# A change to a kernel

A Trainium2 kernel in raw Bass. Each change is traced through the code before it is run; then its result is given, and at the end why.

## The inputs

From the reference program:

~~~python
kernel_name = 'mk_vit_tower_cls_d4_tok_img512_r4_323f3f'
~~~

The reference program's inputs, by name, type and shape:

~~~text
x: float32 [8, 1, 128, 128]
cls_tok: float32 [1, 1, 128]
L0_tok_W1_w: float32 [128, 256]
L0_tok_W1_b: float32 [128]
L0_tok_W1_sw: float32 [128, 256]
L0_tok_W1_sb: float32 [128]
L0_tok_W2_w: float32 [128, 256]
L0_tok_W2_b: float32 [128]
L0_tok_W2_sw: float32 [128, 256]
L0_tok_W2_sb: float32 [128]
L0_tok_W3_w: float32 [128, 128]
L0_tok_W3_b: float32 [128]
L0_tok_eps_in1: float32 [256]
L0_tok_eps_out1: float32 [128]
L0_tok_eps_in2: float32 [256]
L0_tok_eps_out2: float32 [128]
L0_attn_delta_w: float32 [128, 128]
L0_attn_qkv_w: float32 [128, 128]
L0_attn_g1: float32 [16]
L0_attn_g2: float32 [16]
L0_attn_g3: float32 [16]
L0_ffn_g1: float32 [128, 8]
L0_ffn_g2: float32 [8, 128, 8]
L0_ffn_W1: float32 [8, 8, 128, 256]
L0_ffn_b1: float32 [8, 8, 256]
L0_ffn_W2: float32 [8, 8, 256, 128]
L0_ffn_b2: float32 [8, 8, 128]
L1_attn_q_w: float32 [128, 128]
L1_attn_q_b: float32 [128]
L1_attn_q_g: float32 [128]
L1_attn_q_be: float32 [128]
L1_attn_q_m: float32 [128]
L1_attn_q_v: float32 [128]
L1_attn_k_w: float32 [128, 128]
L1_attn_k_b: float32 [128]
L1_attn_k_g: float32 [128]
L1_attn_k_be: float32 [128]
L1_attn_k_m: float32 [128]
L1_attn_k_v: float32 [128]
L1_attn_v_w: float32 [128, 128]
L1_attn_v_b: float32 [128]
L1_attn_v_g: float32 [128]
L1_attn_v_be: float32 [128]
L1_attn_v_m: float32 [128]
L1_attn_v_v: float32 [128]
L1_attn_p_w: float32 [128, 128]
L1_attn_p_b: float32 [128]
L1_attn_p_g: float32 [128]
L1_attn_p_be: float32 [128]
L1_attn_p_m: float32 [128]
L1_attn_p_v: float32 [128]
L1_attn_f1_w: float32 [512, 128]
L1_attn_f1_b: float32 [512]
L1_attn_f1_g: float32 [512]
L1_attn_f1_be: float32 [512]
L1_attn_f1_m: float32 [512]
L1_attn_f1_v: float32 [512]
L1_attn_f2_w: float32 [128, 512]
L1_attn_f2_b: float32 [128]
L1_attn_f2_g: float32 [128]
L1_attn_f2_be: float32 [128]
L1_attn_f2_m: float32 [128]
L1_attn_f2_v: float32 [128]
L1_ffn_W1: float32 [8, 128, 256]
L1_ffn_b1: float32 [8, 256]
L1_ffn_W2: float32 [8, 256, 128]
L1_ffn_b2: float32 [8, 128]
L1_ffn_Wg: float32 [128, 8]
L1_ffn_bg: float32 [8]
L2_attn_W_qkv: float32 [384, 128]
L2_attn_b_qkv: float32 [384]
L2_attn_W_out: float32 [128, 128]
L2_attn_b_out: float32 [128]
L2_ffn_ln_g: float32 [128]
L2_ffn_ln_b: float32 [128]
L2_ffn_w_r: float32 [8, 128]
L2_ffn_b_r: float32 [8]
L2_ffn_W1: float32 [8, 128, 512]
L2_ffn_b1: float32 [8, 512]
L2_ffn_W2: float32 [8, 512, 128]
L2_ffn_b2: float32 [8, 128]
L3_attn_W_qkv: float32 [128, 384]
L3_attn_b_qkv: float32 [384]
L3_attn_W_out: float32 [128, 128]
L3_attn_b_out: float32 [128]
L3_attn_decay_logits: float32 [8]
L3_attn_ln_g: float32 [128]
L3_attn_ln_b: float32 [128]
L3_ffn_gate_w: float32 [16, 128]
L3_ffn_expert_bias: float32 [16]
L3_ffn_shared_gate_up: float32 [256, 128]
L3_ffn_shared_down: float32 [128, 128]
L3_ffn_expert_gate_up: float32 [16, 256, 128]
L3_ffn_expert_down: float32 [16, 128, 128]
~~~

## The kernel

This version passes the check below. Parts that the changes do not touch are left out, as marked.

~~~python
from contextlib import ExitStack
import concourse.bass as bass
import numpy as np
from concourse import mybir
F32 = mybir.dt.float32
BF16 = mybir.dt.bfloat16
ALU = mybir.AluOpType
ACT = mybir.ActivationFunctionType
AX = mybir.AxisListType.X
D = 128
B = 8
PATCH = 16
SIDE = 128 // PATCH
NPATCH = SIDE * SIDE
T = NPATCH + 1
N = B * T
HALF = N // 2
HB = B // 2
H = 8
HD = D // H
VW = HD + 1
TT = 104
NT = N // TT
BANK = 512
PARTS = 32
NFF1 = 512 // D
CONST_BLOCKS = [
# ... lines 28 to 30 left out
CONST_AT = {}
# ... lines 32 to 35 left out
CONST_W = _at
BN_STAGES = ["q", "k", "v", "p", "f2"]
COLS = (["ei1a", "ei1b", "ei2a", "ei2b", "eo1", "eo2", "b1", "b2", "sb1", "sb2", "b3", "cls", "g1", "g2", "g3"]
        + [f"bn_{p}_{s}" for p in "bgemv" for s in BN_STAGES + ["f1_0", "f1_1", "f1_2", "f1_3"]]
        + ["l2bq", "l2bk", "l2bv", "l2bo", "l2g", "l2b", "l3bq", "l3bk", "l3bv", "l3bo", "l3dl", "l3g", "l3b"])
COL = {name: i for i, name in enumerate(COLS)}
NBN = len(BN_STAGES) + 4
MATS = (["w1a", "w1b", "w2a", "w2b", "s1a", "s1b", "s2a", "s2b", "w3", "a0qT", "a0dT", "a0q", "a0d",
         "a1q", "a1k", "a1v", "a1p"] + [f"a1f1_{c}" for c in range(NFF1)] + [f"a1f2_{c}" for c in range(NFF1)]
        + ["a2q", "a2k", "a2v", "a2o", "a3q", "a3k", "a3v", "a3o"])
MAT = {name: i for i, name in enumerate(MATS)}
MATS_FIRST = MAT["a1q"]
ROUTE_W = [72, 8, 8, 16]
ROUTE_AT = [0, 72, 80, 88]
ROUTES = sum(ROUTE_W)
class Moe:
    def __init__(self, layer, experts, hidden, unroll, gated):
        self.layer, self.E, self.U, self.gated = layer, experts, unroll, gated
        self.cols = 3 * hidden if gated else 2 * hidden + hidden // D
        self.I = experts // unroll
        self.C = hidden // D
        self.S = 2 * self.C
        self.groups = max(1, experts // PARTS)
    def expert(self, i, u):
        if self.groups == 1:
            return i * self.U + u, 0, i * self.U + u
        g, r = u % self.groups, i * (self.U // self.groups) + u // self.groups
        return r + g * PARTS, g, r
MOES = [Moe(0, 64, 256, 4, False), Moe(1, 8, 256, 2, False), Moe(2, 8, 512, 2, False), Moe(3, 16, 128, 2, True)]
def tower(nc, patches, consts, sel_d, cols_d, mats_d, route_d, rows_eo, bias_rows,
          w_moe, b2_moe, out):
    ctx = ExitStack()
    with ctx:
        def sb(name, shape, dt=F32):
            return ctx.enter_context(nc.sbuf_tensor(name, shape, dt))
        def sem(name):
            return ctx.enter_context(nc.semaphore(name))
        cst = sb("cst", [D, CONST_W])
        def const(name, k=None, w=None):
            at, width = CONST_AT[name]
            if k is not None:
                at, width = at + k * w, w
            return cst[:, at:at + width]
# ... lines 79 to 86 left out
        xn = sb("xn", [D, N])
        hx = sb("hx", [D, N])
# ... lines 89 to 92 left out
        qm = sb("qm", [D, H, N])
        vtok = sb("vtok", [T, B, H, VW])
        vtok2 = sb("vtok2", [T, 2, H, HD])
        ea = sb("ea", [T, 2, H, T])
        eb = sb("eb", [T, 2, H, T])
        eat = sb("eat", [T, 2, H, T])
        sm = sb("sm", [T, 2, 6, H])
        ytok = sb("ytok", [T, B, D])
        ktok = sb("ktok", [T, B, D])
        vtok1 = sb("vtok1", [T, B, D])
        kv = sb("kv", [D, B, D])
        h1 = sb("h1", [D, NFF1, N])
        sums = sb("sums", [D, 8, B])
        decay = sb("decay", [D, 2, T])
        bnst = sb("bnst", [D, 3, NBN])
        bns = sb("bns", [D, NBN])
        bnb = sb("bnb", [D, NBN])
        small = sb("small", [D, 16])
        nz = sb("nz", [D, 3, 6 + 2 * D])
        g1m = sb("g1m", [D, H])
        NLMAX = NT * 72
# ... lines 114 to 122 left out
        ab = sb("ab", [D, 4, HALF])
        tb = sb("tb", [D, 2, HALF])
        gb = sb("gb", [D, 4, HALF])
        vs = sb("vs", [D, 2, N])
        identb = sb("identb", [D, D], BF16)
        aff = sb("aff", [TT, NT * 16])
        w_sb = [sb(f"w{m.layer}_sb", [D, m.U, m.cols]) for m in MOES]
        ws_sb = sb("ws_sb", [D, 384])
        b2_sb = [sb(f"b2_{m.layer}", [m.E, D]) for m in MOES[:3]]
        ps = ctx.enter_context(nc.psum_tensor("ps", [D, 8, BANK], F32))
        def psb(bank):
            return ps[:, bank, :].bitcast(BF16)
        def pair(k, rows=D):
            return ps[0:rows, 2 * k:2 * k + 2, 0:HALF]
        def two(ap):
            return ap.rearrange("p (a n) -> p a n", a=2)
        def img(ap):
            return ap.rearrange("p (b t) -> p b t", b=B)
        names = """ld_const ld_sel ld_col ld_mat0 ld_mat1 ld_route ld_patch ld_eo ld_bias ld_shared
        dve_chain
        noise_abs noise_root wn_ready emb_g emb_clamped emb_e emb_x emb_proj h_ready
        ln_centred ln_squared ln_var ln_log ln_rstd ln_out ln_post pool_ready identb_ready
        a0_w a0_wsum a0_sq a0_ms a0_log a0_rinv a0_q a0_vF a0_vT a0_vtok a0_scores a0_ea_in a0_eb_in a0_ea a0_eb a0_eT a0_eat a0_v2
        a0_y a0_ytok a0_yT a0_yF a0_out
        bn_std bn_ready a1_qkv a1_v a1_tr a1_tok a1_kv a1_kvm a1_o a1_orelu a1_p a1_prelu a1_x1
        a1_f1 a1_h1 a1_f2 a1_y
        a2_qkv a2_in a2_prod a2_io a2_prod2 a2_hats a2_sig a2_einp a2_e a2_ks a2_qk a2_A a2_vw a2_vs a2_vse a2_t a2_acc a2_r a2_out
        a3_qkv a3_v a3_lam a3_lnlam a3_dec a3_min a3_exp a3_qk a3_vT a3_vtok a3_scores a3_att a3_y a3_ytok a3_yT a3_yF a3_out a3_z
        stored""".split()
        S = {n: sem(n) for n in names}
        rt = {n: sem(f"route_{n}") for n in ("logits", "aff", "d", "e", "parts", "gT", "ready", "shared_h", "shared_a", "shared_g")}
        RT_E = {0: 1, 2: 2, 3: 2}
        RT_T = {0: 2, 1: 4, 2: 6, 3: 7}
        RT_READY = {0: 3, 1: 5, 2: 7, 3: 8}
        moe_done = sem("moe_done")
        mo = [{n: sem(f"m{m}_{n}") for n in ("cb_done", "cb_ready", "h_ready", "a_ready", "g_ready", "g_used")}
              for m in range(4)]
        mo[3]["t_ready"] = sem("m3_t_ready")
        w_loaded = [[sem(f"w{m.layer}_loaded{u}") for u in range(m.U)] for m in MOES]
        def wait(eng, s, value):
            if isinstance(value, int) and value <= 0:
                return
            eng.wait_ge(s, value)
        block = ctx.enter_context(nc.Block())
        def mat(name):
            return mats[:, MAT[name], :]
        def c_(name):
            return col[:, COL[name]:COL[name] + 1]
        @block.sync
        def _(sp):
            sp.dma_start(col[:, :], cols_d).then_inc(S["ld_col"], 16)
            sp.dma_start(eo_rows[:, :, :], rows_eo.rearrange("(o a) n -> o a n", o=1).broadcast_to([D, 2, D])).then_inc(S["ld_eo"], 16)
            sp.dma_start(mats[:, 0:MATS_FIRST, :], mats_d[:, 0:MATS_FIRST, :]).then_inc(S["ld_mat0"], 16)
            sp.dma_start(xp[:, :, :], patches).then_inc(S["ld_patch"], 16)
            sp.dma_start(cst[:, :], consts).then_inc(S["ld_const"], 16)
            sp.dma_start(route_w[:, :], route_d).then_inc(S["ld_route"], 16)
            sp.dma_start(sel[:, :], sel_d).then_inc(S["ld_sel"], 16)
            for m in range(3):
                sp.dma_start(b2_sb[m][:, :], b2_moe[m]).then_inc(S["ld_bias"], 16)
            sp.dma_start(bias_bc[:, :], bias_rows.rearrange("(o n) -> o n", o=1).broadcast_to([D, 32])).then_inc(S["ld_bias"], 16)
            sp.dma_start(mats[:, MATS_FIRST:, :], mats_d[:, MATS_FIRST:, :]).then_inc(S["ld_mat1"], 16)
            for m in MOES:
                L = m.layer
                def load(i, u):
                    e, _, _ = m.expert(i, u)
                    if m.gated:
                        e = e + 1
                    wait(sp, mo[L]["g_used"], ((i - 1) * m.U + u + 1) * m.S)
                    src = w_moe[L][e] if isinstance(e, int) else w_moe[L][bass.ds(e, 1)].rearrange("o p n -> p (o n)")
                    sp.dma_start(w_sb[L][:, u, :], src).then_inc(w_loaded[L][u], 16)
                if m.gated:
                    sp.dma_start(ws_sb[:, :], w_moe[L][0]).then_inc(S["ld_shared"], 16)
                for u in range(m.U):
                    load(0, u)
                with sp.Fori(1, m.I) as i:
                    for u in range(m.U):
                        load(i, u)
            sp.wait_ge(S["h_ready"], 20)
            sp.dma_start(out, h[:, :]).then_inc(S["stored"], 16)
            sp.wait_ge(S["stored"], 16)
        @block.tensor
        def _(pe):
            def mm(o, lhsT, rhs, start=True, stop=True, **kw):
                return nc.tensor.matmul(o, lhsT, rhs, start=start, stop=stop, **kw)
            def full(k, lhsT, src, start=True, stop=True):
                for a in range(2):
                    last = mm(ps[:, 2 * k + a, 0:HALF], lhsT, src[:, a * HALF:(a + 1) * HALF], start, stop)
                return last
            def halves(k, lhsT, src, ready):
                for a in range(2):
                    mm(ps[:, 2 * k + a, 0:HALF], lhsT, src[:, a * HALF:(a + 1) * HALF]).then_inc(ready, 1)
            def ln(k, src):
                for a in range(2):
                    mm(ps[:, a, 0:HALF], const("centre"), src[:, a * HALF:(a + 1) * HALF]).then_inc(S["ln_centred"], 1)
                for a in range(2):
                    pe.wait_ge(S["ln_squared"], 2 * k + a + 1)
                    mm(ps[:, 2 + a, 0:HALF], const("mean"), sq[:, a * HALF:(a + 1) * HALF]).then_inc(S["ln_var"], 1)
            pe.wait_ge(S["ld_patch"], 16)
            for l in range(2):
# ... lines 222 to 225 left out
            pe.wait_ge(S["emb_x"], 1)
            mm(ps[:, 2, :], mat("w3"), t[4][:, 0:BANK]).then_inc(S["emb_proj"], 1)
            pe.wait_ge(S["ld_const"], 16)
            pe.wait_ge(S["h_ready"], 2)
            ln(0, h)
            pe.wait_ge(S["ln_out"], 2)
            pe.wait_ge(S["a0_wsum"], 1)
            halves(2, mat("a0qT"), xn, S["a0_w"])
            for a in range(2):
                pe.wait_ge(S["a0_sq"], a + 1)
                mm(ps[:, 2 + a, 0:HALF], const("blk_mean"), sq[:, a * HALF:(a + 1) * HALF]).then_inc(S["a0_ms"], 1)
            def to_tokens(src, banks, ready):
                for b in range(B):
                    last = nc.tensor.transpose(ps[0:T, banks + b // HB, (b % HB) * D:(b % HB + 1) * D],
                                               src[:, b * T:(b + 1) * T], const("ident"))
                last.then_inc(ready, 1)
# ... lines 242 to 244 left out
            def scores_ij(b):
                for hh in range(H):
                    last = mm(ps[0:T, hh // 4, (hh % 4) * T:(hh % 4 + 1) * T],
                              qm[:, hh, b * T:(b + 1) * T], t[1][:, b * T:(b + 1) * T])
                last.then_inc(S["a0_scores"], 1)
            def scores_ji(b, k, ready):
                for a in range(2):
                    last = mm(ps[0:T, 2 * k + a, 0:HALF].rearrange("p (h t) -> p h t", h=4), t[1][:, b * T:(b + 1) * T],
                              qm[:, 4 * a:4 * a + 4, b * T:(b + 1) * T])
                last.then_inc(ready, 1)
# ... lines 255 to 257 left out
            for b in range(B):
# ... lines 259 to 263 left out
                pe.wait_ge(S["a0_ea"], b + 1)
                wait(pe, S["a0_eat"], b)
                for hh in range(H):
                    last = nc.tensor.transpose(ps[0:T, 4 + hh // 4, (hh % 4) * T:(hh % 4 + 1) * T],
# ... lines 268 to 270 left out
                pe.wait_ge(S["a0_v2"], b + 1)
                wait(pe, S["a0_ytok"], b - 1)
                for hh in range(H):
                    mm(ps[0:T, 6 + b % 2, hh * VW:(hh + 1) * VW], eat[:, b % 2, hh, :], vtok[:, b, hh, :])
# ... lines 275 to 278 left out
            def to_features(done, ready):
                for b in range(B):
                    pe.wait_ge(done, b + 1)
                    last = nc.tensor.transpose(ps[:, b // HB, (b % HB) * T:(b % HB + 1) * T], ytok[:, b, :],
                                               const("ident")[0:T, 0:T])
                last.then_inc(ready, 1)
            to_features(S["a0_ytok"], S["a0_yT"])
            pe.wait_ge(S["a0_yF"], 1)
            halves(1, mat("a0q"), t[3], S["a0_out"])
            def route(m, src, res_src):
                if m.layer == 0:
                    pe.wait_ge(S["identb_ready"], 1)
                w, at = ROUTE_W[m.layer], ROUTE_AT[m.layer]
                for k in range(NT):
                    last = mm(ps[0:TT, 0, k * w:(k + 1) * w], src[:, k * TT:(k + 1) * TT], route_w[:, at:at + w])
                last.then_inc(rt["logits"], 1)
                open_sum(m, src, res_src)
                pe.wait_ge(rt["parts"], m.layer + 1)
                for g in range(m.groups):
                    for k in range(NT):
                        last = nc.tensor.transpose(psb(4 + g)[:, k * TT:(k + 1) * TT],
                                                   parts[:, k, g, :, :].rearrange("p a b -> p (a b)"), identb[0:TT, 0:TT])
                last.then_inc(rt["gT"], 1)
                if not m.gated:
                    for k in range(NT):
                        last = nc.tensor.transpose(ps[0:m.E, 2 + k // 4, (k % 4) * TT:(k % 4 + 1) * TT],
                                                   gates[:, k, 0:m.E], const("ident")[0:TT, 0:TT])
                    last.then_inc(rt["gT"], 1)
            def experts(m, src):
                L, X = m.layer, mo[m.layer]
                W = w_sb[L]
                def broadcast(i, u):
                    _, g, r = m.expert(i, u)
                    n = i * m.U + u
                    wait(pe, X["cb_ready"], n)
                    for a in range(2):
                        last = mm(ps[:, 4 + a, 0:HALF], sel[:, bass.ds(r * D, D)], stack[:, g, a * HALF:(a + 1) * HALF])
                    last.then_inc(X["cb_done"], 1)
                def first(i, u, s):
                    k = (i * m.U + u) * m.S + s
                    c, a = s // 2, s % 2
                    src_a = src[:, a * HALF:(a + 1) * HALF]
                    if s == 0:
                        pe.wait_ge(w_loaded[L][u], (i + 1) * 16)
                        broadcast(i, u)
                    if m.gated:
                        wait(pe, X["a_ready"], k - 1)
                        wait(pe, X["t_ready"], k - 1)
                        for j in range(2):
                            last = mm(ps[:, 2 * a + j, 0:HALF], W[:, u, j * D:(j + 1) * D], src_a)
                    else:
                        wait(pe, X["a_ready"], k - 3)
                        last = mm(ps[:, s % 4, 0:HALF], W[:, u, c * D:(c + 1) * D], src_a)
                    last.then_inc(X["h_ready"], 1)
                def second(i, u, s, final):
                    k = (i * m.U + u) * m.S + s
                    c, a = s // 2, s % 2
                    at = 2 * D if m.gated else (m.C + c) * D
                    pe.wait_ge(X["g_ready"], k + 1)
                    mm(ps[:, 6 + a, 0:HALF], W[:, u, at:at + D], gb[:, s % 4, :], False, final and m.gated).then_inc(X["g_used"], 1)
                AHEAD = 1 if m.gated else 2
                def body(i, final):
                    for u in range(m.U):
                        for s in range(m.S):
                            n = u * m.S + s + AHEAD
                            if n < m.U * m.S:
                                first(i, n // m.S, n % m.S)
                            elif not final:
                                first(i + 1, 0, n - m.U * m.S)
                            second(i, u, s, final and u == m.U - 1 and s >= m.S - 2)
                pe.wait_ge(rt["ready"], RT_READY[L])
                if L == 0:
                    pe.wait_ge(S["ld_sel"], 16)
                for s in range(AHEAD):
                    first(0, 0, s)
                body(0, False)
                with pe.Fori(1, m.I - 1) as i:
                    body(i, False)
                body(m.I - 1, True)
                if not m.gated:
                    if L == 0:
                        pe.wait_ge(S["ld_bias"], 4 * 16)
                    for a in range(2):
                        mm(ps[:, 6 + a, 0:HALF], b2_sb[L][:, :], gT[0:m.E, a * HALF:(a + 1) * HALF],
                           False, True).then_inc(moe_done, 1)
            def open_sum(m, src, res_src):
                full(3, const("ident"), res_src, True, False)
                if m.gated:
                    pe.wait_ge(S["ld_shared"], 16)
                    for a in range(2):
                        for j in range(2):
                            last = mm(ps[:, 2 + 2 * a + j, 0:HALF], ws_sb[:, j * D:(j + 1) * D], src[:, a * HALF:(a + 1) * HALF])
                        last.then_inc(rt["shared_h"], 1)
                    for a in range(2):
                        pe.wait_ge(rt["shared_g"], a + 1)
                        mm(ps[:, 6 + a, 0:HALF], ws_sb[:, 2 * D:3 * D], gb[:, a, :], False, False).then_inc(rt["shared_h"], 1)
            pe.wait_ge(S["h_ready"], 4)
            ln(1, h)
            pe.wait_ge(S["ln_out"], 4)
            pe.wait_ge(S["ld_route"], 16)
            route(MOES[0], xn, h)
            experts(MOES[0], xn)
            pe.wait_ge(S["h_ready"], 6)
            ln(2, h)
            pe.wait_ge(S["ln_out"], 6)
            pe.wait_ge(S["ld_mat1"], 16)
            for k, name in enumerate(("a1q", "a1k", "a1v")):
                full((0, 1, 2)[k], mat(name), xn).then_inc(S["a1_qkv"], 1)
            pe.wait_ge(S["a1_v"], 1)
            to_tokens(t[1], 0, S["a1_tr"])
# ... lines 389 to 407 left out
            last.then_inc(S["a1_f2"], 1)
            pe.wait_ge(S["h_ready"], 8)
            ln(3, h)
            pe.wait_ge(S["ln_out"], 8)
            route(MOES[1], xn, h)
            experts(MOES[1], xn)
            pe.wait_ge(S["h_ready"], 10)
            ln(4, h)
            pe.wait_ge(S["ln_out"], 10)
            for k, name in enumerate(("a2q", "a2k", "a2v")):
                full(k, mat(name), xn).then_inc(S["a2_qkv"], 1)
# ... lines 419 to 428 left out
            for dlt in range(H):
                if dlt:
                    P = const("perm", dlt - 1, D)
# ... lines 432 to 478 left out
        def _(act):
            def fn(o, i, f, **kw):
                return nc.scalar.activation(o, i, f, **kw)
            eps_ln = const("eps")[:, 0:1]
            eps_rms = const("eps")[:, 1:2]
            def half(ap, a):
                return ap[:, a * HALF:(a + 1) * HALF]
            def ln(k):
                for a in range(2):
                    act.wait_ge(S["ln_centred"], 2 * k + a + 1)
                    fn(half(sq, a), ps[:, a, 0:HALF], ACT.Square).then_inc(S["ln_squared"], 1)
                for a in range(2):
                    act.wait_ge(S["ln_var"], 2 * k + a + 1)
                    fn(half(lnv, a), ps[:, 2 + a, 0:HALF], ACT.Ln, bias=eps_ln).then_inc(S["ln_log"], 1)
                for a in range(2):
                    act.wait_ge(S["ln_log"], 2 * k + a + 1)
                    fn(half(rstd, a), half(lnv, a), ACT.Exp, scale=-0.5).then_inc(S["ln_rstd"], 1)
            act.wait_ge(S["ld_col"], 16)
            act.wait_ge(S["ld_eo"], 16)
# ... lines 498 to 524 left out
            for b in range(B):
# ... lines 526 to 529 left out
                act.wait_ge(S["a0_eT"], b + 1)
                wait(act, S["a0_y"], b - 1)
                fn(eat[:, b % 2].rearrange("p (a h) n -> p a (h n)", a=2), pair(2, T), ACT.Copy).then_inc(S["a0_eat"], 1)
            act.wait_ge(S["a0_yT"], 1)
            fn(two(t[3][:, :]), pair(0), ACT.Copy).then_inc(S["a0_yF"], 1)
            def route(m):
                R = rt
                if m.gated:
                    act.wait_ge(R["logits"], m.layer + 1)
                    fn(aff[:, :], ps[0:TT, 0, 0:NT * m.E], ACT.Sigmoid).then_inc(R["aff"], 1)
                    for a in range(2):
                        act.wait_ge(R["shared_h"], a + 1)
                        fn(ab[:, a, :], ps[:, 2 + 2 * a, 0:HALF], ACT.Silu).then_inc(R["shared_a"], 1)
                    return
                if m.layer != 1:
                    act.wait_ge(R["d"], RT_E[m.layer])
                    n = NT * 9 if m.layer == 0 else NT
                    fn(r_s[:, 4, 0:n], r_s[:, 3, 0:n], ACT.Exp).then_inc(R["e"], 1)
                act.wait_ge(R["gT"], RT_T[m.layer])
                fn(gT[0:m.E, 0:4 * TT], ps[0:m.E, 2, 0:4 * TT], ACT.Copy)
                fn(gT[0:m.E, 4 * TT:N], ps[0:m.E, 3, 0:N - 4 * TT], ACT.Copy).then_inc(R["ready"], 1)
            def experts(m, func):
                L, X = m.layer, mo[m.layer]
                def body(i):
                    for u in range(m.U):
                        n = i * m.U + u
                        act.wait_ge(X["cb_done"], n + 1)
                        wait(act, X["g_ready" if not m.gated else "t_ready"], (n - 1) * m.S)
                        fn(two(cb[:, u % 2, :]), pair(2), ACT.Copy).then_inc(X["cb_ready"], 1)
                        for s in range(m.S):
                            k = n * m.S + s
                            act.wait_ge(X["h_ready"], k + 1)
                            wait(act, X["g_ready"], k - 3)
                            if m.gated:
                                fn(ab[:, s, :], ps[:, 2 * s, 0:HALF], func).then_inc(X["a_ready"], 1)
                            else:
                                at = 2 * m.C * D + s // 2
                                bias = w_sb[L][:, u, at:at + 1]
                                fn(ab[:, s % 4, :], ps[:, s % 4, 0:HALF], func, bias=bias).then_inc(X["a_ready"], 1)
                body(0)
                with act.Fori(1, m.I - 1) as i:
                    body(i)
                body(m.I - 1)
            ln(1)
            route(MOES[0])
            experts(MOES[0], ACT.Relu)
            def bn(o, i, k):
                return fn(o, i, ACT.Relu, scale=bns[:, k:k + 1], bias=bnb[:, k:k + 1])
# ... lines 578 to 589 left out
            for c in range(NFF1):
                act.wait_ge(S["a1_f1"], c + 1)
                bn(two(h1[:, c, :]), pair(c % 3), 5 + c).then_inc(S["a1_h1"], 1)
            act.wait_ge(S["a1_f2"], 1)
            bn(two(t[6][:, :]), pair(3), 4).then_inc(S["a1_y"], 1)
# ... lines 595 to 608 left out
            for d in range(1, H):
                act.wait_ge(S["a2_vs"], d)
                wait(act, S["a2_t"], d - 1)
                fn(two(vs[:, d % 2, :]), pair(3), ACT.Copy).then_inc(S["a2_vse"], 1)
            ln(5)
# ... lines 614 to 631 left out
        def _(dve):
            V = nc.vector
            chain = [0]
            def link(ins):
                chain[0] += 1
                ins.then_inc(S["dve_chain"], 1)
                dve.wait_ge(S["dve_chain"], chain[0])
            def bc(ap, *shape):
                return ap.broadcast_to(list(shape))
            def half(ap, a):
                return ap[:, a * HALF:(a + 1) * HALF]
            def per_img(cols_):
                return bc(cols_.unsqueeze(2), D, B, T)
            def pair4(k, rows=D):
                return ps[0:rows, 2 * k:2 * k + 2, 0:HALF].rearrange("p a (b t) -> p a b t", b=HB)
            def img4(ap):
                return ap.rearrange("p (a b t) -> p a b t", a=2, b=HB)
            def ln(k, o=None):
                for a in range(2):
                    dve.wait_ge(S["ln_rstd"], 2 * k + a + 1)
                    V.tensor_tensor((xn if o is None else o)[:, a * HALF:(a + 1) * HALF], ps[:, a, 0:HALF],
                                    rstd[:, a * HALF:(a + 1) * HALF], ALU.mult).then_inc(S["ln_out"], 1)
# ... lines 654 to 668 left out
            E_ = slice(0, BANK)
# ... lines 670 to 696 left out
            def bncols(p):
                return col[:, COL[f"bn_{p}_q"]:COL[f"bn_{p}_q"] + NBN]
# ... lines 699 to 711 left out
            def value_rows(ready, done):
                dve.wait_ge(ready, 1)
                for a in range(2):
                    last = V.tensor_copy(vtok[:, a * HB:(a + 1) * HB, :, 0:HD].rearrange("p b h d -> p (b h) d"),
                                         ps[0:T, a, :].rearrange("p (n d) -> p n d", d=HD))
                last.then_inc(done, 1)
            dve.wait_ge(S["pool_ready"], 1)
            value_rows(S["a0_vT"], S["a0_vtok"])
            def shift(b, pk, j, dst, done):
                stat = sm[:, b % 2, j, :].rearrange("p (a h) -> p a h", a=2)
                link(V.tensor_reduce(stat, pair4(pk, T), AX, ALU.max))
                V.tensor_tensor(dst[:, b % 2].rearrange("p (a h) n -> p a h n", a=2), pair4(pk, T),
                                bc(stat.unsqueeze(3), T, 2, HB, T), ALU.subtract).then_inc(done, 1)
            def shifts(b):
                dve.wait_ge(S["a0_scores"], 2 * b + 1)
                wait(dve, S["a0_y"], b - 1)
                shift(b, 0, 0, ea, S["a0_ea_in"])
                dve.wait_ge(S["a0_scores"], 2 * b + 2)
                shift(b, 1, 1, eb, S["a0_eb_in"])
            def values2(b):
                dve.wait_ge(S["a0_eb"], b + 1)
                link(V.tensor_reduce(sm[:, b % 2, 2, :], eb[:, b % 2], AX, ALU.add))
                link(V.reciprocal(sm[:, b % 2, 3, :], sm[:, b % 2, 2, :]))
                V.tensor_tensor(vtok2[:, b % 2], vtok[:, b, :, 0:HD], bc(sm[:, b % 2, 3, :].unsqueeze(2), T, H, HD),
                                ALU.mult).then_inc(S["a0_v2"], 1)
# ... lines 737 to 756 left out
                    values2(b)
                if b >= 1:
                    y_rows(b - 1, 0, True, S["a0_y"], S["a0_ytok"])
            for a in range(2):
                dve.wait_ge(S["a0_out"], a + 1)
                V.tensor_tensor(half(h, a), half(h, a), ps[:, 2 + a, 0:HALF], ALU.add).then_inc(S["h_ready"], 1)
            def route(m):
                R, E = rt, min(m.E, 8) if m.layer == 0 else m.E
                rows = NT * (9 if m.layer == 0 else 1)
                n = rows * E
                flat = lg[:, 0:n]
                logits = ps[0:TT, 0, 0:n]
                if m.gated:
                    dve.wait_ge(R["aff"], 1)
                    logits = aff[:, :]
                else:
                    dve.wait_ge(R["logits"], m.layer + 1)
                if m.layer == 0:
                    link(V.tensor_copy(flat, logits))
# ... lines 776 to 781 left out
                def re(ap):
                    return ap[:, 0:n].rearrange("p (r e) -> p r e", e=E)
                def along(stat):
                    return bc(stat.unsqueeze(2), TT, rows, E)
# ... lines 786 to 800 left out
                if m.layer in (0, 2):
                    V.tensor_tensor(r_s[:, 3, 0:rows], r_s[:, 1, 0:rows], r_s[:, 0, 0:rows], ALU.subtract).then_inc(R["d"], 1)
                    dve.wait_ge(R["e"], RT_E[m.layer])
                    link(V.tensor_scalar(r_s[:, 5, 0:rows], r_s[:, 4, 0:rows], 1.0, None, ALU.add))
                    link(V.reciprocal(r_s[:, 5, 0:rows], r_s[:, 5, 0:rows]))
# ... lines 806 to 834 left out
                            link(V.tensor_tensor(r, src if j == 0 else r, parts[:, :, g, j, 0:w], ALU.subtract))
                cpy.then_inc(R["parts"], 1)
                dve.wait_ge(R["gT"], RT_T[m.layer])
                for g in range(m.groups):
                    V.tensor_copy(stack[:, g, :], psb(4 + g)[:, 0:N]).then_inc(R["ready"], 1)
            def experts(m):
                L, X = m.layer, mo[m.layer]
                def body(i):
                    for u in range(m.U):
                        n = i * m.U + u
                        for s in range(m.S):
                            k = n * m.S + s
                            a = s % 2
                            cb_a = cb[:, u % 2, a * HALF:(a + 1) * HALF]
                            if s == 0:
                                dve.wait_ge(X["cb_ready"], n + 1)
                            if m.gated:
                                dve.wait_ge(X["h_ready"], k + 1)
                                wait(dve, X["g_ready"], k - 1)
                                V.tensor_tensor(tb[:, s, :], cb_a, ps[:, 2 * s + 1, 0:HALF], ALU.mult).then_inc(X["t_ready"], 1)
                                dve.wait_ge(X["t_ready"], k + 1)
                            dve.wait_ge(X["a_ready"], k + 1)
                            wait(dve, X["g_used"], k - 3)
                            V.tensor_tensor(gb[:, s % 4, :], ab[:, s % 4, :], tb[:, s, :] if m.gated else cb_a,
                                            ALU.mult).then_inc(X["g_ready"], 1)
                body(0)
                with dve.Fori(1, m.I - 1) as i:
                    body(i)
                body(m.I - 1)
                for a in range(2):
                    if m.gated:
                        dve.wait_ge(X["g_used"], m.E * m.S - 1 + a)
                    else:
                        dve.wait_ge(moe_done, 2 * L + a + 1)
                    V.tensor_copy(half(h, a), ps[:, 6 + a, 0:HALF]).then_inc(S["h_ready"], 1)
            ln(1)
            route(MOES[0])
            experts(MOES[0])
            ln(2)
            dve.wait_ge(S["a1_tr"], 1)
            V.tensor_copy(ktok[:, :, :].rearrange("p (a b) n -> p a (b n)", a=2), ps[0:T, 0:2, :]).then_inc(S["a1_tok"], 1)
            dve.wait_ge(S["a1_kv"], 1)
            V.tensor_tensor(kv[:, :, :], ps[:, 4:6, :].rearrange("p a (b n) -> p (a b) n", n=D),
                            bc(const("blk_kv").unsqueeze(1), D, B, D), ALU.mult).then_inc(S["a1_kvm"], 1)
            dve.wait_ge(S["a1_prelu"], 1)
            V.tensor_tensor(t[5][:, :], xn[:, :], t[4][:, :], ALU.add).then_inc(S["a1_x1"], 1)
            dve.wait_ge(S["a1_x1"], 1)
            link(V.tensor_tensor(h[:, :], h[:, :], t[5][:, :], ALU.add))
            dve.wait_ge(S["a1_y"], 1)
            V.tensor_tensor(h[:, :], h[:, :], t[6][:, :], ALU.add).then_inc(S["h_ready"], 2)
            ln(3)
            route(MOES[1])
            experts(MOES[1])
            ln(4)
            q, k_, v = t[0], t[1], t[2]
            dve.wait_ge(S["a2_in"], 1)
            link(V.tensor_reduce(sums[:, 0, :], img(q[:, :]), AX, ALU.add))
            dve.wait_ge(S["a2_in"], 2)
# ... lines 893 to 907 left out
            V.tensor_tensor(img4(t[6][:, :]), pair4(3),
                            bc(sums[:, 4, :].rearrange("p (a b) -> p a b", a=2).unsqueeze(3), D, 2, HB, T),
                            ALU.subtract).then_inc(S["a2_einp"], 1)
            dve.wait_ge(S["a2_sig"], 1)
            link(V.tensor_tensor(t[9][:, :], t[9][:, :], t[5][:, :], ALU.mult))
# ... lines 913 to 919 left out
            for d in range(H):
                if d + 1 < H:
                    dve.wait_ge(S["a2_ks"], d + 1)
                    wait(dve, S["a2_A"], d)
                    V.tensor_tensor(two(t[3 + (d + 1) % 2][:, :]), two(q[:, :]), pair(0), ALU.mult).then_inc(S["a2_qk"], 1)
                dve.wait_ge(S["a2_A"], d + 1)
                if d == 0:
                    V.tensor_tensor(two(t[5][:, :]), two(v[:, :]), pair(1), ALU.mult).then_inc(S["a2_t"], 1)
                else:
                    dve.wait_ge(S["a2_vse"], d)
                    wait(dve, S["a2_acc"], d - 2)
                    V.tensor_tensor(two(t[7 + d % 2][:, :]), two(vs[:, d % 2, :]), pair(1), ALU.mult).then_inc(S["a2_t"], 1)
            dve.wait_ge(S["a2_acc"], H - 1)
            V.tensor_tensor(t[5][:, :], t[5][:, :], t[9][:, :], ALU.mult).then_inc(S["a2_r"], 1)
            for a in range(2):
                dve.wait_ge(S["a2_out"], a + 1)
                V.scalar_tensor_tensor(half(h, a), ps[:, 4 + a, 0:HALF], c_("l2bo"), half(h, a),
                                       ALU.add, ALU.add).then_inc(S["h_ready"], 1)
            ln(5)
            dve.wait_ge(S["ln_out"], 12)
            V.tensor_tensor(h[:, :], h[:, :], xn[:, :], ALU.add).then_inc(S["h_ready"], 2)
            ln(6, hx)
            dve.wait_ge(S["ln_out"], 14)
            V.tensor_scalar(hx[:, :], hx[:, :], c_("l2g"), c_("l2b"), ALU.mult, ALU.add).then_inc(S["ln_post"], 1)
            route(MOES[2])
            experts(MOES[2])
            ln(7)
            for k, name in enumerate(("l3bq", "l3bk")):
                dve.wait_ge(S["a3_qkv"], k + 1)
                V.tensor_scalar(two(t[k][:, :]), pair(k), c_(name), 0.0, ALU.add, ALU.min).then_inc(S["a3_min"], 1)
                link(V.tensor_scalar(two(t[3 + k][:, :]), pair(k), c_(name), 0.0, ALU.add, ALU.max))
# ... lines 951 to 958 left out
            def mask(b):
                dve.wait_ge(S["a3_scores"], b + 1)
                wait(dve, S["a3_y"], b - 1)
                V.tensor_tensor(ea[:, b % 2].rearrange("p (a h) n -> p (a h) n", a=2).rearrange("p (a h) n -> p a h n", a=2),
                                pair4(1 + b % 2, T), bc(const("causal")[0:T, :].unsqueeze(1).unsqueeze(1), T, 2, HB, T),
                                ALU.mult).then_inc(S["a3_att"], 1)
# ... lines 965 to 968 left out
                y_rows(b, 1e-6, False, S["a3_y"], S["a3_ytok"])
            ln(8, t[5])
            dve.wait_ge(S["ln_out"], 18)
            link(V.tensor_scalar(t[5][:, :], t[5][:, :], c_("l3g"), c_("l3b"), ALU.mult, ALU.add))
            V.tensor_tensor(h[:, :], h[:, :], t[5][:, :], ALU.add).then_inc(S["h_ready"], 2)
            ln(9)
            route(MOES[3])
            experts(MOES[3])
        @block.gpsimd
        def _(pool):
            nc.gpsimd.memset(parts[:, :, :, :, :], 0.0)
            nc.gpsimd.memset(vtok[:, :, :, :], 1.0).then_inc(S["pool_ready"], 1)
            for d in range(1, H):
                pool.wait_ge(S["a2_t"], d + 1)
                wait(pool, S["a2_acc"], d - 1)
                nc.gpsimd.tensor_tensor(t[5][:, :], t[5][:, :], t[7 + d % 2][:, :], ALU.add).then_inc(S["a2_acc"], 1)
def constants():
    blk = np.kron(np.eye(H), np.ones((HD, HD)))
    c = np.zeros((D, CONST_W), np.float32)
    def put(name, a):
        at, w = CONST_AT[name]
        c[:a.shape[0], at:at + a.shape[1]] = a
# ... lines 991 to 997 left out
    put("rev", np.tile(16.0 - np.arange(16), (D, 1)))
    put("index", np.tile(np.arange(T, dtype=np.float64), (D, 1)))
# ... lines 1000 to 1004 left out
    put("eps", np.tile([1e-5, 1.1920929e-07], (D, 1)))
# ... lines 1006 to 1009 left out
def kernel(**inputs):
# ... lines 1011 to 1016 left out
    def heads(a):
        return a.reshape((H, 3, HD) + a.shape[1:]).swapaxes(0, 1).reshape((3, D) + a.shape[1:])
    def tile_heads(a):
        return np.tile(a, H)
# ... lines 1021 to 1036 left out
    col.update(l2bo=x["L2_attn_b_out"], l2g=x["L2_ffn_ln_g"], l2b=x["L2_ffn_ln_b"], l3bo=x["L3_attn_b_out"],
               l3dl=np.repeat(x["L3_attn_decay_logits"], HD), l3g=x["L3_attn_ln_g"], l3b=x["L3_attn_ln_b"])
# ... lines 1039 to 1053 left out
    def pack(l, e, f):
        w1, w2, b1 = (x[f"L{l}_ffn_{n}"] for n in ("W1", "W2", "b1"))
        return np.concatenate([w1.reshape(e, D, f), w2.reshape(e, f // D, D, D).transpose(0, 2, 1, 3).reshape(e, D, f),
                               b1.reshape(e, f // D, D).transpose(0, 2, 1)], axis=2)
# ... lines 1058 to 1070 left out
    for name, a in data.items():
        a = np.ascontiguousarray(a)
        arrays[f"in_{name}"] = a
        ap[name] = nc.dram_tensor(f"in_{name}", a.shape, mybir.dt.from_np(a.dtype), kind="ExternalInput").ap()
    out = nc.dram_tensor("out", (D, N), F32, kind="ExternalOutput").ap()
# ... lines 1076 to 1080 left out
~~~

## The check

Each version is built for the chip and then run in the instruction-level simulator with its race detector on. The run must end, and the outputs must be finite and agree with the reference within bounds. A version can fail by a data race, a semaphore race, a deadlock, NaN or inf, wrong values, a read of memory that it has not written, or a refusal by the build. The simulator fills memory that was never written with NaN and refuses most reads of bytes that still belong to an earlier tile.

## Change 1, to the kernel above

~~~diff
--- before.py
+++ after.py
@@ -3,6 +3,7 @@
 import numpy as np
 from concourse import mybir
 F32 = mybir.dt.float32
+F32R = mybir.dt.float32r
 BF16 = mybir.dt.bfloat16
 ALU = mybir.AluOpType
 ACT = mybir.ActivationFunctionType
@@ -53,7 +54,9 @@
         self.layer, self.E, self.U, self.gated = layer, experts, unroll, gated
         self.cols = 3 * hidden if gated else 2 * hidden + hidden // D
         self.I = experts // unroll
+        self.n0 = self.k0 = self.i0 = 0
         self.C = hidden // D
+        self.F = 2 * hidden if gated else hidden
         self.S = 2 * self.C
         self.groups = max(1, experts // PARTS)
     def expert(self, i, u):
@@ -61,7 +64,9 @@
             return i * self.U + u, 0, i * self.U + u
         g, r = u % self.groups, i * (self.U // self.groups) + u // self.groups
         return r + g * PARTS, g, r
-MOES = [Moe(0, 64, 256, 4, False), Moe(1, 8, 256, 2, False), Moe(2, 8, 512, 2, False), Moe(3, 16, 128, 2, True)]
+MOES = [Moe(0, 64, 256, 4, False), Moe(1, 8, 256, 4, False), Moe(2, 8, 512, 4, False), Moe(3, 16, 128, 4, True)]
+for _m, _next in zip(MOES, MOES[1:]):
+    _next.n0, _next.k0, _next.i0 = _m.n0 + _m.E, _m.k0 + _m.E * _m.S, _m.i0 + _m.I
 def tower(nc, patches, consts, sel_d, cols_d, mats_d, route_d, rows_eo, bias_rows,
           w_moe, b2_moe, out):
     ctx = ExitStack()
@@ -98,10 +103,10 @@
         eat = sb("eat", [T, 2, H, T])
         sm = sb("sm", [T, 2, 6, H])
         ytok = sb("ytok", [T, B, D])
-        ktok = sb("ktok", [T, B, D])
+        ktok = ytok
         vtok1 = sb("vtok1", [T, B, D])
         kv = sb("kv", [D, B, D])
-        h1 = sb("h1", [D, NFF1, N])
+        h1 = qm[:, 0:NFF1, :]
         sums = sb("sums", [D, 8, B])
         decay = sb("decay", [D, 2, T])
         bnst = sb("bnst", [D, 3, NBN])
@@ -126,7 +131,10 @@
         vs = sb("vs", [D, 2, N])
         identb = sb("identb", [D, D], BF16)
         aff = sb("aff", [TT, NT * 16])
-        w_sb = [sb(f"w{m.layer}_sb", [D, m.U, m.cols]) for m in MOES]
+        rings = [sb(f"w{m.layer}_sb", [D, m.U, m.cols]) for m in (MOES[0], MOES[2])]
+        w_sb = [rings[0], rings[0], rings[1], rings[1]]
+        xr = sb("xr", [D, 2, N], F32R)
+        wr = sb("wr", [D, 2, 2, max(m.F for m in MOES)], F32R)
         ws_sb = sb("ws_sb", [D, 384])
         b2_sb = [sb(f"b2_{m.layer}", [m.E, D]) for m in MOES[:3]]
         ps = ctx.enter_context(nc.psum_tensor("ps", [D, 8, BANK], F32))
@@ -141,7 +149,7 @@
         names = """ld_const ld_sel ld_col ld_mat0 ld_mat1 ld_route ld_patch ld_eo ld_bias ld_shared
         dve_chain
         noise_abs noise_root wn_ready emb_g emb_clamped emb_e emb_x emb_proj h_ready
-        ln_centred ln_squared ln_var ln_log ln_rstd ln_out ln_post pool_ready identb_ready
+        ln_centred ln_squared ln_var ln_log ln_rstd ln_out ln_post x_split pool_ready identb_ready
         a0_w a0_wsum a0_sq a0_ms a0_log a0_rinv a0_q a0_vF a0_vT a0_vtok a0_scores a0_ea_in a0_eb_in a0_ea a0_eb a0_eT a0_eat a0_v2
         a0_y a0_ytok a0_yT a0_yF a0_out
         bn_std bn_ready a1_qkv a1_v a1_tr a1_tok a1_kv a1_kvm a1_o a1_orelu a1_p a1_prelu a1_x1
@@ -155,10 +163,9 @@
         RT_T = {0: 2, 1: 4, 2: 6, 3: 7}
         RT_READY = {0: 3, 1: 5, 2: 7, 3: 8}
         moe_done = sem("moe_done")
-        mo = [{n: sem(f"m{m}_{n}") for n in ("cb_done", "cb_ready", "h_ready", "a_ready", "g_ready", "g_used")}
-              for m in range(4)]
-        mo[3]["t_ready"] = sem("m3_t_ready")
-        w_loaded = [[sem(f"w{m.layer}_loaded{u}") for u in range(m.U)] for m in MOES]
+        X = {n: sem(f"moe_{n}") for n in ("cb_done", "cb_ready", "h_ready", "a_ready", "t_ready", "g_ready", "g_used",
+                                          "w_split", "w_split_hi")}
+        w_loaded = [sem(f"w_loaded{u}") for u in range(4)]
         def wait(eng, s, value):
             if isinstance(value, int) and value <= 0:
                 return
@@ -187,16 +194,24 @@
                     e, _, _ = m.expert(i, u)
                     if m.gated:
                         e = e + 1
-                    wait(sp, mo[L]["g_used"], ((i - 1) * m.U + u + 1) * m.S)
+                    if L > 0 and isinstance(i, int) and i == 0:
+                        prev = MOES[L - 1]
+                        sp.wait_ge(X["g_used"], prev.k0 + (prev.E - prev.U + u + 1) * prev.S)
+                    if not (isinstance(i, int) and i == 0):
+                        sp.wait_ge(X["g_used"], ((i - 1) * m.U + u + 1) * m.S + m.k0)
                     src = w_moe[L][e] if isinstance(e, int) else w_moe[L][bass.ds(e, 1)].rearrange("o p n -> p (o n)")
-                    sp.dma_start(w_sb[L][:, u, :], src).then_inc(w_loaded[L][u], 16)
+                    sp.dma_start(w_sb[L][:, u, 0:m.cols], src).then_inc(w_loaded[u], 16)
                 if m.gated:
                     sp.dma_start(ws_sb[:, :], w_moe[L][0]).then_inc(S["ld_shared"], 16)
                 for u in range(m.U):
                     load(0, u)
-                with sp.Fori(1, m.I) as i:
+                if m.I == 2:
                     for u in range(m.U):
-                        load(i, u)
+                        load(1, u)
+                else:
+                    with sp.Fori(1, m.I) as i:
+                        for u in range(m.U):
+                            load(i, u)
             sp.wait_ge(S["h_ready"], 20)
             sp.dma_start(out, h[:, :]).then_inc(S["stored"], 16)
             sp.wait_ge(S["stored"], 16)
@@ -305,33 +320,36 @@
                                                    gates[:, k, 0:m.E], const("ident")[0:TT, 0:TT])
                     last.then_inc(rt["gT"], 1)
             def experts(m, src):
-                L, X = m.layer, mo[m.layer]
+                L = m.layer
                 W = w_sb[L]
                 def broadcast(i, u):
                     _, g, r = m.expert(i, u)
-                    n = i * m.U + u
+                    n = i * m.U + u + m.n0
                     wait(pe, X["cb_ready"], n)
                     for a in range(2):
                         last = mm(ps[:, 4 + a, 0:HALF], sel[:, bass.ds(r * D, D)], stack[:, g, a * HALF:(a + 1) * HALF])
                     last.then_inc(X["cb_done"], 1)
+                def three_pass(o, w, c, a):
+                    for n, (wh, xh) in enumerate(((0, 0), (0, 1), (1, 0))):
+                        last = mm(o, wr[:, w, wh, c * D:(c + 1) * D], xr[:, xh, a * HALF:(a + 1) * HALF], n == 0, n == 2)
+                    return last
                 def first(i, u, s):
-                    k = (i * m.U + u) * m.S + s
+                    k = (i * m.U + u) * m.S + s + m.k0
                     c, a = s // 2, s % 2
-                    src_a = src[:, a * HALF:(a + 1) * HALF]
                     if s == 0:
-                        pe.wait_ge(w_loaded[L][u], (i + 1) * 16)
+                        pe.wait_ge(X["w_split"], i * m.U + u + 1 + m.n0)
                         broadcast(i, u)
                     if m.gated:
                         wait(pe, X["a_ready"], k - 1)
-                        wait(pe, X["t_ready"], k - 1)
+                        wait(pe, X["t_ready"], k - m.k0 - 1)
                         for j in range(2):
-                            last = mm(ps[:, 2 * a + j, 0:HALF], W[:, u, j * D:(j + 1) * D], src_a)
+                            last = three_pass(ps[:, 2 * a + j, 0:HALF], u % 2, j, a)
                     else:
                         wait(pe, X["a_ready"], k - 3)
-                        last = mm(ps[:, s % 4, 0:HALF], W[:, u, c * D:(c + 1) * D], src_a)
+                        last = three_pass(ps[:, s % 4, 0:HALF], u % 2, c, a)
                     last.then_inc(X["h_ready"], 1)
                 def second(i, u, s, final):
-                    k = (i * m.U + u) * m.S + s
+                    k = (i * m.U + u) * m.S + s + m.k0
                     c, a = s // 2, s % 2
                     at = 2 * D if m.gated else (m.C + c) * D
                     pe.wait_ge(X["g_ready"], k + 1)
@@ -347,13 +365,15 @@
                                 first(i + 1, 0, n - m.U * m.S)
                             second(i, u, s, final and u == m.U - 1 and s >= m.S - 2)
                 pe.wait_ge(rt["ready"], RT_READY[L])
+                pe.wait_ge(S["x_split"], 2 * L + 2)
                 if L == 0:
                     pe.wait_ge(S["ld_sel"], 16)
                 for s in range(AHEAD):
                     first(0, 0, s)
                 body(0, False)
-                with pe.Fori(1, m.I - 1) as i:
-                    body(i, False)
+                if m.I > 2:
+                    with pe.Fori(1, m.I - 1) as i:
+                        body(i, False)
                 body(m.I - 1, True)
                 if not m.gated:
                     if L == 0:
@@ -549,15 +569,16 @@
                 fn(gT[0:m.E, 0:4 * TT], ps[0:m.E, 2, 0:4 * TT], ACT.Copy)
                 fn(gT[0:m.E, 4 * TT:N], ps[0:m.E, 3, 0:N - 4 * TT], ACT.Copy).then_inc(R["ready"], 1)
             def experts(m, func):
-                L, X = m.layer, mo[m.layer]
+                L = m.layer
                 def body(i):
                     for u in range(m.U):
                         n = i * m.U + u
-                        act.wait_ge(X["cb_done"], n + 1)
-                        wait(act, X["g_ready" if not m.gated else "t_ready"], (n - 1) * m.S)
+                        act.wait_ge(X["cb_done"], n + 1 + m.n0)
+                        if not (isinstance(n, int) and n < 2):
+                            act.wait_ge(X["g_ready"], (n - 1) * m.S + m.k0)
                         fn(two(cb[:, u % 2, :]), pair(2), ACT.Copy).then_inc(X["cb_ready"], 1)
                         for s in range(m.S):
-                            k = n * m.S + s
+                            k = n * m.S + s + m.k0
                             act.wait_ge(X["h_ready"], k + 1)
                             wait(act, X["g_ready"], k - 3)
                             if m.gated:
@@ -567,8 +588,9 @@
                                 bias = w_sb[L][:, u, at:at + 1]
                                 fn(ab[:, s % 4, :], ps[:, s % 4, 0:HALF], func, bias=bias).then_inc(X["a_ready"], 1)
                 body(0)
-                with act.Fori(1, m.I - 1) as i:
-                    body(i)
+                if m.I > 2:
+                    with act.Fori(1, m.I - 1) as i:
+                        body(i)
                 body(m.I - 1)
             ln(1)
             route(MOES[0])
@@ -760,6 +782,11 @@
             for a in range(2):
                 dve.wait_ge(S["a0_out"], a + 1)
                 V.tensor_tensor(half(h, a), half(h, a), ps[:, 2 + a, 0:HALF], ALU.add).then_inc(S["h_ready"], 1)
+            def split_x(src, L):
+                dve.wait_ge(*{0: (S["ln_out"], 4), 1: (S["ln_out"], 8), 2: (S["ln_post"], 1), 3: (S["ln_out"], 20)}[L])
+                V.tensor_copy(xr[:, 0, :], src[:, :]).then_inc(S["x_split"], 1)
+                dve.wait_ge(S["x_split"], 2 * L + 1)
+                V.tensor_tensor(xr[:, 1, :], src[:, :], xr[:, 0, :].bitcast(F32), ALU.subtract).then_inc(S["x_split"], 1)
             def route(m):
                 R, E = rt, min(m.E, 8) if m.layer == 0 else m.E
                 rows = NT * (9 if m.layer == 0 else 1)
@@ -838,36 +865,52 @@
                 for g in range(m.groups):
                     V.tensor_copy(stack[:, g, :], psb(4 + g)[:, 0:N]).then_inc(R["ready"], 1)
             def experts(m):
-                L, X = m.layer, mo[m.layer]
-                def body(i):
+                L = m.layer
+                def split(i, u):
+                    n = i * m.U + u
+                    w, hi, lo = w_sb[L][:, u, 0:m.F], wr[:, u % 2, 0, 0:m.F], wr[:, u % 2, 1, 0:m.F]
+                    dve.wait_ge(w_loaded[u], (i + 1 + m.i0) * 16)
+                    if not (isinstance(n, int) and n < 2):
+                        dve.wait_ge(X["h_ready"], (n - 1) * m.S + m.k0)
+                    V.tensor_copy(hi, w).then_inc(X["w_split_hi"], 1)
+                    dve.wait_ge(X["w_split_hi"], n + 1 + m.n0)
+                    V.tensor_tensor(lo, w, hi.bitcast(F32), ALU.subtract).then_inc(X["w_split"], 1)
+                def body(i, final):
                     for u in range(m.U):
                         n = i * m.U + u
                         for s in range(m.S):
-                            k = n * m.S + s
+                            k = n * m.S + s + m.k0
+                            if s == 1 and u + 1 < m.U:
+                                split(i, u + 1)
+                            elif s == 1 and not final:
+                                split(i + 1, 0)
                             a = s % 2
                             cb_a = cb[:, u % 2, a * HALF:(a + 1) * HALF]
                             if s == 0:
-                                dve.wait_ge(X["cb_ready"], n + 1)
+                                dve.wait_ge(X["cb_ready"], n + 1 + m.n0)
                             if m.gated:
                                 dve.wait_ge(X["h_ready"], k + 1)
                                 wait(dve, X["g_ready"], k - 1)
                                 V.tensor_tensor(tb[:, s, :], cb_a, ps[:, 2 * s + 1, 0:HALF], ALU.mult).then_inc(X["t_ready"], 1)
-                                dve.wait_ge(X["t_ready"], k + 1)
+                                dve.wait_ge(X["t_ready"], k - m.k0 + 1)
                             dve.wait_ge(X["a_ready"], k + 1)
                             wait(dve, X["g_used"], k - 3)
                             V.tensor_tensor(gb[:, s % 4, :], ab[:, s % 4, :], tb[:, s, :] if m.gated else cb_a,
                                             ALU.mult).then_inc(X["g_ready"], 1)
-                body(0)
-                with dve.Fori(1, m.I - 1) as i:
-                    body(i)
-                body(m.I - 1)
+                split(0, 0)
+                body(0, False)
+                if m.I > 2:
+                    with dve.Fori(1, m.I - 1) as i:
+                        body(i, False)
+                body(m.I - 1, True)
                 for a in range(2):
                     if m.gated:
-                        dve.wait_ge(X["g_used"], m.E * m.S - 1 + a)
+                        dve.wait_ge(X["g_used"], m.k0 + m.E * m.S - 1 + a)
                     else:
                         dve.wait_ge(moe_done, 2 * L + a + 1)
                     V.tensor_copy(half(h, a), ps[:, 6 + a, 0:HALF]).then_inc(S["h_ready"], 1)
             ln(1)
+            split_x(xn, 0)
             route(MOES[0])
             experts(MOES[0])
             ln(2)
@@ -883,6 +926,7 @@
             dve.wait_ge(S["a1_y"], 1)
             V.tensor_tensor(h[:, :], h[:, :], t[6][:, :], ALU.add).then_inc(S["h_ready"], 2)
             ln(3)
+            split_x(xn, 1)
             route(MOES[1])
             experts(MOES[1])
             ln(4)
@@ -941,6 +985,7 @@
             ln(6, hx)
             dve.wait_ge(S["ln_out"], 14)
             V.tensor_scalar(hx[:, :], hx[:, :], c_("l2g"), c_("l2b"), ALU.mult, ALU.add).then_inc(S["ln_post"], 1)
+            split_x(hx, 2)
             route(MOES[2])
             experts(MOES[2])
             ln(7)
@@ -972,6 +1017,7 @@
             link(V.tensor_scalar(t[5][:, :], t[5][:, :], c_("l3g"), c_("l3b"), ALU.mult, ALU.add))
             V.tensor_tensor(h[:, :], h[:, :], t[5][:, :], ALU.add).then_inc(S["h_ready"], 2)
             ln(9)
+            split_x(xn, 3)
             route(MOES[3])
             experts(MOES[3])
         @block.gpsimd
~~~

### Trace

1. The hunks in order.
- `F32R` is named.
- `Moe` gains `n0`, `k0`, `i0` and `F`. `U` becomes 4 for every layer, and a loop sets the offsets.
- `ktok = ytok`; `h1 = qm[:, 0:NFF1, :]`.
- `w_sb` becomes two rings shared by layers 0/1 and 2/3. `xr` and `wr` (F32R) are new.
- `x_split` is added. One semaphore set `X` and four `w_loaded` serve all layers.
- SP: new first-trip waits, width `0:m.cols`, and two-trip layers unrolled.
- PE: `three_pass` into banks 0-3, waits on `w_split` and `x_split`, shifted counts.
- ACT: shifted counts; the cb guard of the gated layer moves from `t_ready` to `g_ready`.
- DVE: `split_x`, `split`, shifted counts, four `split_x` calls.

2. Offsets. E is 64, 8, 8, 16; S is 4, 4, 8, 2; I is 16, 2, 2, 4. Thus n0 is 0, 64, 72, 80; k0 is 0, 256, 288, 352; i0 is 0, 16, 18, 20. Per layer, `cb_done`, `cb_ready`, `w_split` and `w_split_hi` rise E times; `h_ready`, `a_ready`, `g_ready` and `g_used` rise E*S times. The bases match what earlier layers leave. `t_ready` rises only in layer 3, and both of its waits use k - k0.

3. Ring reuse, layer 0 to 1. Does SP overwrite a slot still in use? The first trip waits for `g_used` at `prev.k0 + (prev.E - prev.U + u + 1) * prev.S`: 244 for u=0 and 256 for u=3, the last `second` at n = 60 and n = 63. That matmul follows `g_ready`, which follows `a_ready` (ACT's bias read) and the split that read W. Trip 1 of layer 1 waits for 260 + 4u, the end of expert u. Layer 2 to 3: u=0 waits 288 + 5*8 = 328, and u=3 waits 352. Every reader of the slot has finished.

4. `w_loaded[u]` counts. Layer 0 leaves 16*16 = 256; layer 1, i=0 waits (0+1+16)*16 = 272; layer 3, i=3 waits 24*16. The Trainium skill's DMA page warns that two DMAs in flight on one semaphore can fill each other's counts. Each next load of slot u is issued only after a `g_used` that follows the DVE wait on the previous load, layer 1 to 2 included, where the rings differ but the wait stands. One DMA per semaphore is in flight at a time.

5. `wr` reuse. Slot u%2 equals n%2 because U=4. `split` for n waits `h_ready >= (n-1)*S + k0`, so every `first` of expert n-2 has completed: n=2 in layer 0 waits 4, n=63 waits 248. For n<2 in a later layer, DVE has already waited on `moe_done`, raised by PE matmuls behind all the firsts; the skill's TensorE page states that matmuls complete in program order. `lo` reads `hi` after `w_split_hi >= n + 1 + n0`. PE reads both after `w_split`, raised by the later write. The slot is ordered.

6. Can the split deadlock? In layer 0, expert n, PE reaches `first(n+1, 0)` at s=2 and waits w_split n+2 (by count). DVE issues that split at s=1 of n, ahead of gb(n,1). It needs `h_ready >= 4n`, already passed at s=0, and the load of n+1, which needs `g_used` through n-3. PE has issued all those seconds. Gated: PE's `first(n+1, 0)` at s=1 needs the split DVE issues at the start of its s=1, needing `h_ready >= 352 + 2n` and the load of n+1. Nothing points backwards. Last trip: `body(m.I - 1, True)` makes no split past the end, and splits total E.

7. Loop trips. I=2: body(0), body(1, True), loops skipped on three engines, SP unrolled. I=16: body(0), 1..14, body(15); the split at i=14 covers (15, 0). SP runs 1..15. Counts agree on all four.

8. cb in the gated layer. ACT waits `g_ready >= (n-1)*2 + 352` before writing slot u%2. gb of expert n-2 follows its tb multiply, the reader of cb. DVE reaches that gb without needing cb n, so there is no cycle. For n<2 the previous layer's readers precede the `h_ready` that led to this layer. The new guard is stronger than the old.

9. ab and gb with S=2 reuse slots at distance 2, while the waits ask only k-3. Does the shift loosen this? `first(k)` is issued after `second(k-2)`, which waited `g_ready >= k-1`; PE matmuls complete in order, so `h_ready` at k+1 implies both that `ab` was read and that `gb` was read. ACT and DVE write after it. PSUM banks 2a+j are guarded by `a_ready` k-1 and `t_ready` k-352-1. This holds on every trip.

10. `xr`. `split_x` waits ln_out 4, ln_out 8, ln_post 1, ln_out 20; ln(1), ln(3), ln(9) end at exactly 4, 8, 20. Its second instruction waits 2L+1, PE waits 2L+2. Old PE readers finished before the previous `moe_done`. All 520 columns of both planes are written.

11. Legality and values. Both matmul operands are F32R; DVE writes F32R and reads it back as F32 in SBUF, start partition 0 throughout. `hi` is written over 0:F, and W's first products read columns c*D below F (256, 256, 512, 256). Gated F=256 covers j=0,1; the second product still takes W at 256:384 in F32. Passes hi*hi, hi*lo, lo*hi are accumulated with start only on the first, in a bank no other open group uses; banks 6/7 hold the long sum. The missing lo*lo is second order. The Trainium skill does not say how many bits float32r keeps, nor whether a builder limits it as a matmul operand; routing stays on F32 `xn`/`hx`.

12. Aliases. `ktok` is written after `a1_tr`, long after `to_features` read `ytok` in layer 0; layer 3 writes `ytok` after the a1 kv product. `h1` lies in the first four planes of `qm`, read in layer 0 before `a0_out`. The writes of `qm` for layer 3 are in omitted lines; no printed line shows a reliance on old `qm` contents.

13. Space. Per partition: xr +4160, wr +8192, rings 24672 against 23632 (+1040), ktok -4096, h1 -8320. Net +976 bytes. The total cannot be formed from printed lines; growth is small.

14. End counts. DVE waits `g_used` at 352 + 32 - 1 + a, that is 383 then 384, the last seconds of halves 0 and 1. `h_ready` of S is untouched and still reaches 20.

15. Weighing. No fault follows from a printed line. The riskiest new access is the overwrite of `wr` slot u%2, closed by `dve.wait_ge(X["h_ready"], (n - 1) * m.S + m.k0)`. Remaining doubt lies with the F32R operands, the 976 bytes and layer 3's unseen `qm` writes. The forecast is a pass.

Verdict before the run: it passes the check (chance of passing: 82 in 100).

### Result

The version passed the check.

## Why change 1 passed

A near version failed with a semaphore race:

~~~text
SemaphoreRace: SP (I-141) increments semaphore 229:w_loaded1 from 288 to 304 and is not ordered after DVE (I-4383)'s wait for it >= 288, which can be met by SP (I-135) (incremented it to 288) and also by this update: on hardware the wait may pass after either.
~~~

From that version to this one:

~~~diff
--- before.py
+++ after.py
@@ -195,6 +195,7 @@
                     if m.gated:
                         e = e + 1
-                    if L in (1, 3) and isinstance(i, int) and i == 0 and u == 0:
-                        sp.wait_ge(X["g_used"], m.k0)
+                    if L > 0 and isinstance(i, int) and i == 0:
+                        prev = MOES[L - 1]
+                        sp.wait_ge(X["g_used"], prev.k0 + (prev.E - prev.U + u + 1) * prev.S)
                     if not (isinstance(i, int) and i == 0):
                         sp.wait_ge(X["g_used"], ((i - 1) * m.U + u + 1) * m.S + m.k0)
~~~

The most fragile place is the handover from layer 1 to layer 2. The weights move to the other ring there, so no bytes are overwritten, yet `w_loaded[u]` is still shared.

DVE's `split(1, 1)` in layer 1 waits for (1+1+16)*16 = 288. Layer 2's first load of slot 1 raises the same semaphore to 304. The near version made SP wait only for `L in (1, 3)` at `u == 0`, so nothing held that load behind DVE's wait. The message names this pair: 288 to 304 on `w_loaded1`, against the wait for >= 288.

In this version SP first waits for `g_used` >= 256 + (8-4+1+1)*4 = 280, the last `second` of expert 5 in layer 1. That matmul follows `g_ready`, `a_ready`, `h_ready` and `w_split`, and `w_split` follows DVE's wait for 288. The increment is therefore ordered after the wait.

The deciding rule is behind the message: an increment that could also meet a wait must be ordered after it, or after the increments that the wait counts. The DMA page gives the chip's reason: with two DMAs in flight on one semaphore, early engine completions of the later can fill the earlier one's count. Harm from the near version on a chip is not run.

The trace in hindsight. Step 4 decided it: it required one DMA in flight per semaphore and named the layer 1 to 2 handover, "where the rings differ but the wait stands". That is exactly the near version's fault. Step 3 gave the values for the other two handovers; 280 for slot 1 at this one was left uncomputed. Step 15 ranked the `wr` overwrite as riskiest, while the tested weakness was the shared `w_loaded`.

The counts 244, 256, 328, 352 and the net 976 bytes recount correctly.

Step 12 rests partly on left-out lines for `ytok` and `qm`. The pass settles its doubts, the F32R operands and the space only for the build and simulator.

To carry over. When several layers come to share DMA semaphores, check at each layer handover that the next load on a semaphore is issued only after the consumer's wait for the previous count, or after the loads which that wait counts have completed, even where the new load goes to a different buffer.
